# A change to a kernel

A Trainium2 kernel in Tile for eight cores. Each change is traced through the code before it is run; then its result is given, and at the end why.

## The inputs

From the reference program:

~~~python
kernel_name = 'mk_macaron_d1_jaxref_r4_16e6c2'
_drawn_inputs = setup_float32
def setup_float32(seed: int=0):
    np.random.seed(seed)
    _w = jnp.asarray
    def _L0_attn_setup():
        import jax, jax.numpy as jnp
        import numpy as np
        B, T, C = (4, 1024, 256)
        H = 16
        LS = 64
        EPS = 1e-06
        def rmsnorm(x, w):
            xf = x.astype(jnp.float32)
            y = xf * jax.lax.rsqrt(jnp.mean(xf * xf, axis=-1, keepdims=True) + EPS)
            return y.astype(x.dtype) * w
        key = jax.random.key(0)
        k1, k2, k3 = jax.random.split(key, 3)
        x = jax.random.normal(k1, (B, T, C), dtype=jnp.float32)
        w_qkv = jax.random.normal(k2, (C, 3 * C), dtype=jnp.float32) * (1.0 / np.sqrt(C))
        ln_w = jnp.ones((C,), dtype=jnp.float32)
        w_proj = jax.random.normal(k3, (C, C), dtype=jnp.float32) * (1.0 / np.sqrt(C))
        return {'x': x, 'w_qkv': w_qkv, 'ln_w': ln_w, 'w_proj': w_proj}
    _L0_attn_in = _L0_attn_setup()
    def _L0_ffn_setup():
        import jax, jax.numpy as jnp
        import numpy as np
        B, S, H = (4, 512, 256)
        E, K = (8, 2)
        I_R, I_S = (4 * H, 8 * H)
        CAP_FACTOR = 1.25
        SCALE = 1.0
        key = jax.random.key(0)
        ks = jax.random.split(key, 9)
        std = 0.02
        return {'x': jax.random.normal(ks[0], (B, S, H), jnp.float32), 'router_w': std * jax.random.normal(ks[1], (E, H), jnp.float32), 'rg': std * jax.random.normal(ks[2], (E, H, I_R), jnp.float32), 'ru': std * jax.random.normal(ks[3], (E, H, I_R), jnp.float32), 'rd': std * jax.random.normal(ks[4], (E, I_R, H), jnp.float32), 'sg': std * jax.random.normal(ks[5], (H, I_S), jnp.float32), 'su': std * jax.random.normal(ks[6], (H, I_S), jnp.float32), 'sd': std * jax.random.normal(ks[7], (I_S, H), jnp.float32)}
    _L0_ffn_in = _L0_ffn_setup()
    _d = {'L0_attn_x': _L0_attn_in['x'], 'L0_attn_w_qkv': _L0_attn_in['w_qkv'], 'L0_attn_ln_w': _L0_attn_in['ln_w'], 'L0_attn_w_proj': _L0_attn_in['w_proj'], 'L0_ffn_router_w': _L0_ffn_in['router_w'], 'L0_ffn_rg': _L0_ffn_in['rg'], 'L0_ffn_ru': _L0_ffn_in['ru'], 'L0_ffn_rd': _L0_ffn_in['rd'], 'L0_ffn_sg': _L0_ffn_in['sg'], 'L0_ffn_su': _L0_ffn_in['su'], 'L0_ffn_sd': _L0_ffn_in['sd']}
    _x0 = _d['L0_attn_x']
    _d['L0_attn_x'] = jax.random.normal(jax.random.fold_in(jax.random.key(0), 1), (2, 2048, 256), dtype=_x0.dtype)
    del _x0
    return _d
def setup_float32(seed=0):
    import zlib
    import numpy as np
    out = dict(_drawn_inputs(seed))
    spreads = {'L0_attn_ln_w': (1.0, 0.2)}
    factors = {'L0_ffn_router_w': 3.758, 'L0_ffn_rg': 3.293, 'L0_ffn_ru': 3.254, 'L0_ffn_rd': 3.248}
    for name, (base, spread) in spreads.items():
        noise = np.random.default_rng([zlib.crc32(name.encode()), seed]).standard_normal(out[name].shape)
        drawn = base * np.exp(spread * noise) if base else spread * noise
        out[name] = jnp.asarray(drawn.astype(out[name].dtype))
    for name, factor in factors.items():
        out[name] = (out[name] * factor).astype(out[name].dtype)
    return out
def setup_inputs():
    return {k: jnp.asarray(v).astype(jnp.bfloat16) for k, v in setup_float32(0).items()}
~~~

## The kernel

This version passes the check below. Parts that the changes do not touch are left out, as marked.

~~~python
from contextlib import nullcontext
import numpy as np
import ml_dtypes
import concourse.bass as bass
from concourse import mybir
from concourse.replica_groups import get_cc_xor_peer_info
F32 = mybir.dt.float32
BF = mybir.dt.bfloat16
FH = mybir.dt.float16
I32 = mybir.dt.int32
U32 = mybir.dt.uint32
ALU = mybir.AluOpType
ACTF = mybir.ActivationFunctionType
AX = mybir.AxisListType.X
GROUPS = [list(range(8))]
CORE = ("core_a", "core_b", "hbm")
EPS_LN = 1e-5
EPS_ATT = 1e-6
EPS_MOE = float(np.finfo(np.float32).eps)
NEG = -1e30
def input_shard_spec():
    return {
        "L0_attn_x": ("core_a", ("core_b", "hbm"), None),
        "L0_ffn_rg": (CORE, None, None),
        "L0_ffn_ru": (CORE, None, None),
        "L0_ffn_rd": (CORE, None, None),
    }
def _constants():
# ... lines 29 to 37 left out
    before = np.zeros((128, 15, 4, 8), np.float32)
# ... lines 39 to 47 left out
    causal = np.tile(causal1, (1, 8))
# ... lines 49 to 57 left out
    ca = np.concatenate([causal, basel.reshape(128, 1024), np.tile(caust, (1, 4))], axis=1).astype(
# ... lines 59 to 67 left out
    ebase = np.tile(640.0 * e8, 4)
# ... lines 69 to 80 left out
def kernel(tc, ins, outs):
# ... lines 82 to 95 left out
    ):
        with tc.high_priority():
            pid = nc.gpsimd.partition_id()
        xb = pp.tile([128, 4, 256], BF, name="xb")
# ... lines 100 to 102 left out
        cb = cp.tile([128, cb_np.shape[1]], BF, name="cb")
        nc.scalar.dma_start(out=cb[:], in_=cb_d[:, :])
        scr = cp.tile([128, 1], F32, name="scr")
        zeros = cp.tile([128, 512], BF, name="zeros")
        nc.vector.memset(zeros[:], 0.0)
        table = nc.scalar.activation(scr[:], zeros[:, 0:1], ACTF.Silu)
        cf = cp.tile([128, cf_np.shape[1]], F32, name="cf")
        ch = cp.tile([128, ch_np.shape[1]], FH, name="ch")
        lnw = cp.tile([128, 2], BF, name="lnw")
# ... lines 112 to 130 left out
        rw = cp.tile([8, 256], BF, name="rw")
        nc.sync.dma_start(out=rw[:], in_=ins["L0_ffn_router_w"][:, :])
        w_sg = wp.tile([128, 2, 2048], BF, name="w_sg")
        w_su = wp.tile([128, 2, 2048], BF, name="w_su")
        w_sd = wp.tile([128, 16, 256], BF, name="w_sd")
        w_rg = wp.tile([128, 2, 1024], BF, name="w_rg")
        w_ru = wp.tile([128, 2, 1024], BF, name="w_ru")
        w_rd = wp.tile([128, 8, 256], BF, name="w_rd")
        w_qkv = wp.tile([128, 2, 768], BF, name="w_qkv")
        w_pr = wp.tile([128, 2, 256], BF, name="w_pr")
        ca = cp.tile([128, ca_np.shape[1]], BF, name="ca")
# ... lines 142 to 150 left out
        def hold(w, src):
            nc.gpsimd.tensor_copy(w[(slice(0, 1), 0, slice(0, 1))], src)
        def load_routed(src):
            for w, n in ((w_rg, "rg"), (w_ru, "ru"), (w_rd, "rd")):
                hold(w, src)
                nc.sync.dma_start(out=w[:], in_=ins["L0_ffn_" + n][0].rearrange("(k p) i -> p k i", p=128))
        def load_rest(src):
            hold(w_sd, src)
            nc.sync.dma_start(out=w_sd[:], in_=ins["L0_ffn_sd"].rearrange("(k p) i -> p k i", p=128))
            hold(w_qkv, src)
            nc.sync.dma_start(out=w_qkv[:], in_=ins["L0_attn_w_qkv"].rearrange("(k p) i -> p k i", p=128))
            hold(w_pr, src)
            nc.sync.dma_start(out=w_pr[:], in_=ins["L0_attn_w_proj"].rearrange("(k p) i -> p k i", p=128))
            nc.gpsimd.tensor_copy(ca[0:1, 0:1], src)
            nc.sync.dma_start(out=ca[:], in_=ca_d[:, :])
        def warm(n):
            wps = ps.tile([128, 512], F32, name="wps", tag="gu", bufs=6)
            for _ in range(n):
                nc.tensor.matmul(wps[:], zeros[:, 0:128], zeros[:], start=True, stop=True)
        rwT = cp.tile([128, 2, 8], BF, name="rwT")
        rsum = cp.tile([128, 8], F32, name="rsum")
        osel = cp.tile([32, 4], BF, name="osel")
        before = cp.tile([32, 8, 32], BF, name="before")
        def router_setup():
            tp = ps.tile([128, 2, 8], BF, name="tp", tag="tp")
            for k in range(2):
                nc.tensor.transpose(tp[:, k, :], rw[:, k * 128 : (k + 1) * 128], ident[0:8, 0:8])
            nc.vector.tensor_copy(rwT[:], tp[:])
        def router_sums():
            rsp = ps.tile([128, 8], F32, name="rsp", tag="tp")
            for k in range(2):
                nc.tensor.matmul(rsp[:], ones, rwT[:, k, :], start=k == 0, stop=k == 1)
            nc.vector.tensor_copy(rsum[:], rsp[:])
        def core_setup():
            with tc.issue_after(pows[-1].ins):
                nc.gpsimd.tensor_copy(osel[:], oselc[:, bass.ds(pid * 4, 4)])
                nc.gpsimd.tensor_copy(
                    before[:].rearrange("p c x -> p (c x)"), beforec[:, bass.ds((7 - pid) * 32, 256)]
                )
        iotaw = cp.tile([128, 128, 8], FH, name="iotaw")
        hmask = cp.tile([128, 2, 8, 64], FH, name="hmask")
        lnq = cp.tile([128, 2], F32, name="lnq")
        vbd = pp.tile([128, 4, 2, 8, 2, 17], FH, name="vbd")
        every = pp.tile([128, 4, 8, 256], BF, name="every")
        def list_setup():
            nc.vector.tensor_copy(iotaw[:], iota0.unsqueeze(2).broadcast_to((128, 128, 8)))
        def late_setup():
            with tc.issue_after(pows[-1].ins):
                nc.gpsimd.memset(vbd[:], 0.0)
                nc.gpsimd.memset(vbd[0:64, :, :, :, 0, 16:17], 1.0)
                nc.gpsimd.memset(vbd[64:128, :, :, :, 1, 16:17], 1.0)
            nc.vector.tensor_tensor(lnq[:], lnw[:], lnw[:], ALU.mult)
            nc.vector.tensor_scalar(lnq[:], lnq[:], 0.25, None, ALU.mult)
            for k in range(2):
                nc.vector.tensor_scalar(
                    hmask[:, k].rearrange("p h c -> p (h c)"), hmaskc, lnq[:, k : k + 1], None, ALU.mult
                )
# ... lines 208 to 214 left out
        def powm(out_ap, in_ap, n):
            with tc.high_priority():
                pows.append(nc.gpsimd.tensor_tensor(out_ap, in_ap, mhalf[:, 0:n], ALU.pow))
        def ln_stats(xt, mv, tiles):
            for t in tiles:
                st = wk.tile([128, 6], F32, name="st", tag="st", bufs=4)
                nc.vector.bn_stats(st[:], xt[:, t, :])
                nc.vector.bn_aggr(mv[:, t, :], st[:])
        def ln_rstd(mv, rstd, t0, n):
            ve = wk.tile([128, n], F32, name="ve", tag="ve%d" % n, bufs=4)
            nc.vector.tensor_scalar(ve[:], mv[:, t0 : t0 + n, 1], EPS_LN, None, ALU.add)
            powm(rstd[:, t0 : t0 + n], ve[:], n)
        def ln_apply(xt, xln, mv, rstd, t, eng):
            return eng.tensor_scalar(
                xln, xt[:, t, :], mv[:, t, 0:1], rstd[:, t : t + 1], ALU.subtract, ALU.mult
            )
        def transposed(xln, xlnT, t):
            tp = ps.tile([128, 2, 128], FH, name="tp", tag="tp")
            for k in range(2):
                nc.tensor.transpose(tp[:, k, :], xln[:, t, k * 128 : (k + 1) * 128], identh)
            nc.scalar.copy(xlnT[:, :, t * 128 : (t + 1) * 128], tp[:])
        def glu(w_g, w_u, k_it, rhsT, n, hT):
            for it in range(k_it):
                s = slice(it * 128, (it + 1) * 128)
                gu = ps.tile([128, 2, 256], F32, name="gu", tag="gu", bufs=6)
                for w, o in ((w_g, gu[:, 0, :n]), (w_u, gu[:, 1, :n])):
                    for k in range(2):
                        nc.tensor.matmul(o, w[:, k, s], rhsT[:, k, :n], start=k == 0, stop=k == 1)
                a = wk.tile([128, 512], F32, name="a", tag="silu", bufs=5)
                nc.scalar.activation(a[:, :n], gu[:, 0, :n], ACTF.Silu)
                last = nc.vector.tensor_tensor(hT[:, it, :n], gu[:, 1, :n], a[:, :n], ALU.mult)
            return last
        def ffn(layer, xt, xln, xlnT, mv, rstd, xraw=None, front=None):
            L = str(layer)
            rows = nc.dram_tensor("rows" + L, (128, 8, 1024), FH)
            eo = nc.dram_tensor("eo" + L, (8, 128, 1280), BF)
            b48 = (128, 4, 8)
            b248 = (128, 2, 4, 8)
            lg = wk.tile([128, 4, 8], F32, name="lg")
            mx = pp.tile([128, 4, 8], F32, name="mx", tag="mx")
            is01 = pp.tile([128, 2, 4, 8], F32, name="is01", tag="is01")
            selT = pp.tile([32, 128], BF, name="selT", tag="selT")
            selA = pp.tile([32, 8, 128], BF, name="selA", tag="selA")
            hS = pp.tile([128, 16, 512], BF, name="hS", tag="hS")
            xg = pp.tile([128, 5, 256], FH, name="xg", tag="xg")
            idx = wk.tile([128, 2, 4], I32, name="idx")
            wv = wk.tile([128, 2, 4], F32, name="wv")
            d = {}
            def router_logits():
                lp = ps.tile([128, 4, 8], F32, name="lp", tag="tp")
                for t in range(4):
                    ts = slice(t * 128, (t + 1) * 128)
                    for k in range(2):
                        src = xlnT if xraw is None else xraw
                        nc.tensor.matmul(lp[:, t, :], src[:, k, ts], rwT[:, k, :], start=k == 0, stop=k == 1)
                d["lp"] = lp
            def router_offset():
                mw = wk.tile([128, 4, 8], F32, name="mw")
                nc.vector.tensor_tensor(
                    mw[:], mv[:, :, 0:1].broadcast_to(b48), rsum[:].unsqueeze(1).broadcast_to(b48), ALU.mult
                )
                d["mw"] = mw
            def router_top2():
# ... lines 278 to 281 left out
                mi = wk.tile([128, 4, 8], U32, name="mi")
# ... lines 283 to 292 left out
                sel = wk.tile([128, 4, 8], BF, name="sel")
                d["sel"] = sel
                nc.vector.tensor_tensor(sel[:], is01[:, 0], is01[:, 1], ALU.add)
            def selection_transposed():
                sel = d["sel"]
                sT = ps.tile([32, 128], F32, name="sT", tag="tp")
                nc.tensor.matmul(sT[:], sel[:].rearrange("p t e -> p (t e)"), ident, start=True, stop=True)
                nc.vector.tensor_copy(selT[:], sT[:])
# ... lines 301 to 317 left out
            def own_column():
                op = ps.tile([128, 8, 4], F32, name="op", tag="tp")
                for c in range(8):
                    nc.tensor.matmul(op[:, c, :], selA[:, c, :], osel[:], start=True, stop=True)
                own = wk.tile([128, 32], BF, name="own")
                nc.vector.tensor_copy(own[:], op[:].rearrange("p c t -> p (c t)"))
                d["own"] = own
            def own_places():
                own = d["own"]
                pp2 = ps.tile([128, 2, 32], F32, name="pp2", tag="tp")
                nc.tensor.matmul(pp2[:, 0, :], ones, own[:], start=True, stop=True)
                nc.tensor.matmul(pp2[:, 1, :], tri2, own[:], start=True, stop=True)
                scn = wk.tile([128, 32], F32, name="scn")
                nc.vector.tensor_tensor_scan(scn[:], scanm, pp2[:, 0, :], 0.0, ALU.mult, ALU.add)
                val = wk.tile([128, 32], I32, name="val")
                nc.vector.scalar_tensor_tensor(val[:], scn[:], 4095.0, pp2[:, 1, :], ALU.add, ALU.add)
                lo_i = wk.tile([128, 32], I32, name="lo_i")
                nc.vector.tensor_scalar(lo_i[:], val[:], 127, None, ALU.bitwise_and)
                hi = wk.tile([128, 32], I32, name="hi")
                nc.vector.tensor_scalar(hi[:], val[:], 7, None, ALU.arith_shift_right)
                lo = wk.tile([128, 32], FH, name="lo")
                nc.vector.tensor_copy(lo[:], lo_i[:])
                hoh = wk.tile([128, 5, 32], FH, name="hoh")
# ... lines 341 to 347 left out
                rh = wk.tile([128, 5, 32], FH, name="rh")
                nc.vector.tensor_tensor(rh[:], hoh[:], rowid.unsqueeze(1).broadcast_to(b532), ALU.mult)
                d["lo"], d["rh"] = lo, rh
                d["lp2"] = ps.tile([128, 5], F32, name="lp2", tag="tp")
            def one_hot(jb):
                oh = wk.tile([128, 128, 8], FH, name="oh", tag="oh", bufs=4)
                nc.vector.tensor_tensor(
                    oh[:],
                    iotaw[:],
                    d["lo"][:, jb * 8 : jb * 8 + 8].unsqueeze(1).broadcast_to((128, 128, 8)),
                    ALU.is_equal,
                )
                d["oh", jb] = oh
            def place(jb):
                for j in range(8 * jb, 8 * jb + 8):
                    nc.tensor.matmul(
                        d["lp2"][:], d["oh", jb][:, :, j % 8], d["rh"][:, :, j], start=j == 0, stop=j == 31
                    )
            def fetch():
                lst = wk.tile([128, 5], I32, name="lst")
# ... lines 368 to 379 left out
            def pe(it, c0=0, n=512, eng=None):
                s = slice(it * 128, (it + 1) * 128)
                if n == 256:
                    gu = ps.tile([128, 2, 256], F32, name="gu", tag="gu", bufs=6)
                    g, u = gu[:, 0, :], gu[:, 1, :]
                else:
                    g = ps.tile([128, 512], F32, name="g", tag="gu", bufs=6)[:]
                    u = ps.tile([128, 512], F32, name="u", tag="gu", bufs=6)[:]
                for w, o in ((w_sg, g), (w_su, u)):
                    for k in range(2):
                        nc.tensor.matmul(o, w[:, k, s], xlnT[:, k, c0 : c0 + n], start=k == 0, stop=k == 1)
                a = wk.tile([128, 512], F32, name="a", tag="silu", bufs=5)
                silus.append(nc.scalar.activation(a[:, :n], g, ACTF.Silu))
                if eng is not None:
                    us = wk.tile([128, 256], F32, name="us", tag="us", bufs=3)
# ... lines 395 to 398 left out
            def mul(it, c0=0, n=512):
                if (it, c0) not in ua:
                    return
                u, a = ua.pop((it, c0))
                nc.vector.scalar_tensor_tensor(hS[:, it, c0 : c0 + n], u, 0.5, a[:, :n], ALU.mult, ALU.mult)
            def token_scale():
                ms = wk.tile([128, 4], F32, name="ms")
                nc.vector.tensor_tensor(ms[:], rstd[:], rstd[:], ALU.mult)
                nc.vector.tensor_tensor(ms[:], ms[:], mv[:, :, 1], ALU.mult)
                nc.vector.tensor_scalar(ms[:], ms[:], EPS_MOE, None, ALU.add)
                r2 = wk.tile([128, 4], F32, name="r2")
                powm(r2[:], ms[:], 4)
                d["r2"] = r2
            def combine_weights():
                r2 = d["r2"]
                if xraw is not None:
                    nc.vector.tensor_tensor(r2[:], r2[:], rstd[:], ALU.mult)
                dd = wk.tile([128, 4], F32, name="dd")
                nc.vector.tensor_tensor(dd[:], mx[:, :, 0], mx[:, :, 1], ALU.subtract)
                nc.vector.tensor_tensor(dd[:], dd[:], r2[:], ALU.mult)
                th = wk.tile([128, 4], F32, name="th")
                nc.scalar.activation(th[:], dd[:], ACTF.Tanh, scale=0.5)
                hw = wk.tile([128, 2, 4], F32, name="hw")
                d["th"], d["hw"] = th, hw
            def carry():
                cap = ps.tile([32, 128], F32, name="cap", tag="tp")
                for c in range(8):
                    nc.tensor.matmul(cap[:], before[:, c, :], selA[:, c, :], start=c == 0, stop=c == 7)
                d["cap"] = cap
            def token_places():
                th, hw = d["th"], d["hw"]
                nc.vector.tensor_scalar(hw[:, 0], th[:], 0.25, 0.25, ALU.mult, ALU.add)
                nc.vector.tensor_scalar(hw[:, 1], th[:], -0.25, 0.25, ALU.mult, ALU.add)
                car = wk.tile([32, 1], F32, name="car")
                nc.vector.tensor_reduce(car[:], d["cap"][:], AX, ALU.add)
                posT = wk.tile([32, 128], F32, name="posT")
                nc.vector.tensor_tensor_scan(posT[:], onesf[0:32, :], selT[:], car[:], ALU.mult, ALU.add)
                posh = wk.tile([32, 128], FH, name="posh")
                nc.vector.tensor_scalar(posh[:], posT[:], -1.0, 1000.0, ALU.add, ALU.min)
                d["posh"] = posh
            def token_index():
                pt2 = ps.tile([128, 32], FH, name="pt2", tag="tp")
                nc.tensor.transpose(pt2[:], d["posh"][:], identh[0:32, 0:32])
                po = wk.tile([128, 32], I32, name="po")
                nc.vector.tensor_copy(po[:], pt2[:])
                hio = wk.tile([128, 32], I32, name="hio")
                nc.vector.tensor_scalar(hio[:], po[:], 7, None, ALU.arith_shift_right)
                va = wk.tile([128, 4, 8], F32, name="va")
                nc.vector.tensor_scalar(va[:].rearrange("p t e -> p (t e)"), po[:], 640.0, None, ALU.is_lt)
                r1 = wk.tile([128, 32], F32, name="r1")
                nc.vector.scalar_tensor_tensor(r1[:], hio[:], -639.0, ebase, ALU.mult, ALU.add)
                va2 = wk.tile([128, 2, 4, 8], F32, name="va2")
                nc.vector.tensor_tensor(va2[:], is01[:], va[:].unsqueeze(1).broadcast_to(b248), ALU.mult)
                ro = wk.tile([128, 4, 8], F32, name="ro")
# ... lines 453 to 455 left out
                vs = wk.tile([128, 2, 4], F32, name="vs")
                nc.vector.tensor_reduce(vs[:], va2[:], AX, ALU.add)
                rr = wk.tile([128, 2, 4, 8], F32, name="rr")
                nc.vector.tensor_tensor(rr[:], va2[:], ro[:].unsqueeze(1).broadcast_to(b248), ALU.mult)
                nc.vector.tensor_tensor(wv[:], d["hw"][:], vs[:], ALU.mult)
                idxf = wk.tile([128, 2, 4], F32, name="idxf")
# ... lines 462 to 466 left out
            def ahead(n, lag=3, eng=None):
                for _ in range(n):
                    pe(*half[done[0]], eng=eng)
                    done[0] += 1
                    behind(lag)
            def behind(lag):
                while done[1] < done[0] - lag:
                    mul(*half[done[1]])
                    done[1] += 1
# ... lines 476 to 561 left out
            def down(t, ks=range(16)):
                if ks[0] == 0:
                    acc[t] = ps.tile([128, 256], F32, name="dp", tag="gu", bufs=6)
# ... lines 565 to 574 left out
            def own_tokens():
                token_places()
                token_index()
                for t in range(4):
                    for i in range(2):
                        nc.gpsimd.tensor_scalar(wdiag[:, t, i, :], identh, wv[:, i, t : t + 1], None, ALU.mult)
            wdiag = pp.tile([128, 4, 2, 128], FH, name="wdiag", tag="wdiag")
            eos = pp.tile([128, 5, 256], BF, name="eos", tag="eos")
# ... lines 583 to 586 left out
            ) as cc:
                for ch_, (i0, ni) in enumerate(chunks):
                    n = ni * 128
                    xgT = wk.tile([128, 2, 256], FH, name="xgT", tag="xgT")
                    tp = ps.tile([128, 2, 256], FH, name="tp", tag="tp")
# ... lines 592 to 599 left out
                    hR = wk.tile([128, 8, 256], BF, name="hR", tag="hR")
                    last = glu(w_rg, w_ru, 8, xgT, n, hR)
                    for i in range(ni):
                        ep = ps.tile([128, 256], F32, name="ep", tag="gu", bufs=6)
# ... lines 604 to 621 left out
            def gather(t, only=None, yg=None):
                if yg is None:
                    yg = wk.tile([128, 2, 256], BF, name="yg", tag="yg", bufs=4)
                for i in range(2) if only is None else (only,):
                    gather_one(yg, i, t)
                return yg
            def gather_one(yg, i, t):
                nc.gpsimd.indirect_dma_start(
                    out=yg[:, i, :],
                    out_offset=None,
                    in_=eo_v,
                    in_offset=bass.IndirectOffsetOnAxis(ap=idx[:, i, t : t + 1], axis=0),
                )
            def combine(t, yg):
                for i in range(2):
                    nc.tensor.matmul(acc[t][:], wdiag[:, t, i, :], yg[:, i, :], start=False, stop=i == 1)
                return acc[t]
            def rest(n):
                ahead(min(n, total - done[0]), 1)
                behind(0)
            yield gather, combine, down, rest
        def tile_steps(t, h, xt, xnew, xlnT2):
# ... lines 644 to 656 left out
            xl = wk.tile([128, 1, 256], FH, name="xl", bufs=4)
            st = wk.tile([128, 6], F32, name="st", tag="st", bufs=4)
            ve = wk.tile([128, 1], F32, name="ve", tag="ve1", bufs=4)
# ... lines 660 to 675 left out
            tp = ps.tile([128, 2, 128], FH, name="tp", tag="tp")
# ... lines 677 to 679 left out
            xT = wk.tile([128, 2, 256], FH, name="xT", bufs=4)
# ... lines 681 to 686 left out
            qk = ps.tile([128, 512], F32, name="qk", tag="gu", bufs=6)
# ... lines 688 to 690 left out
            ssq = wk.tile([128, 2], F32, name="ssq", bufs=4)
            sqj = wk.tile([128, 256], BF, name="sqj", bufs=4)
# ... lines 693 to 697 left out
            rqk = wk.tile([128, 2], F32, name="rqk", bufs=4)
            nc.vector.tensor_scalar(ssq[:], ssq[:], 1.0 / 256, EPS_ATT, ALU.mult, ALU.add)
            yield "rqk", "G", 664, (("ssq",),), None, ()
            powm(rqk[:], ssq[:], 2)
            qn = wk.tile([128, 256], FH, name="qn", bufs=3)
            kn = wk.tile([128, 256], FH, name="kn", bufs=3)
            yield "qn", "D", 392, (("rqk",),), None, ()
            nc.vector.tensor_scalar(qn[:], qk[:, 0:256], rqk[:, 0:1], None, ALU.mult)
            yield "kn", "A", 358, (("qn",),), None, ("qk%d" % t,)
            nc.scalar.activation(kn[:], qk[:, 256:512], ACTF.Copy, scale=rqk[:, 1:2])
            yield "tq", "P", 264, (("kn",), ("qn",)), ("tp", "tq%d" % t), ()
            tq = ps.tile([128, 4, 128], FH, name="tq", tag="tp")
            for i in range(4):
                nc.tensor.transpose(
                    tq[:, i, :], (qn, kn)[i // 2][:, i % 2 * 128 : i % 2 * 128 + 128], identh
                )
            yield "qT", "A", 478, (("tq",),), None, ("tq%d" % t,)
            qkT = wk.tile([128, 4, 128], FH, name="qkT", bufs=4)
            nc.scalar.copy(qkT[:], tq[:])
            kbd = wk.tile([128, 2, 2, 8, 64], FH, name="kbd", bufs=3)
            nm = wk.tile([128, 16], F32, name="nm", bufs=4)
            S, ST = {}, {}
            h.update(kbd=kbd, qkT=qkT, ST=ST)
            for k in range(2):
                yield "kb%d" % k, "D", 602, (("qT",),), None, ()
                shape = (128, 2, 8, 64)
                nc.vector.tensor_tensor(
                    kbd[:, k],
                    qkT[:, 2 + k, :].rearrange("p (g c) -> p g c", g=2).unsqueeze(2).broadcast_to(shape),
                    hmask[:, k].unsqueeze(1).broadcast_to(shape),
                    ALU.mult,
                )
                yield "S%d" % k, "P", 700, (("kb%d" % k,),), ("gu", "S%d%d" % (k, t)), ()
                S[k] = ps.tile([128, 512], F32, name="S", tag="gu", bufs=6)
                nc.tensor.matmul(S[k][:], ident, causal, start=True, stop=False, skip_group_check=True)
                for g in range(2):
                    nc.tensor.matmul(
                        S[k][64 * g : 64 * g + 64, :],
                        qkT[:, k, 64 * g : 64 * g + 64],
                        kbd[:, k, g].rearrange("p h c -> p (h c)"),
                        start=False,
                        stop=True,
                        skip_group_check=True,
                    )
            for k in range(2):
                yield "nm%d" % k, "D", 598, (("S%d" % k,),), None, ("S%d%d" % (k, t),)
                nc.vector.tensor_reduce(
                    nm[:, 8 * k : 8 * k + 8], S[k][:].rearrange("p (h c) -> p h c", c=64), AX, ALU.max, negate=True
                )
            nmb = wk.tile([128, 2, 16], BF, name="nmb", bufs=4)
            yield "nb", "D", 290, (("nm1",), ("nm0",)), None, ()
            nc.vector.tensor_copy(nmb[:, 0, :], nm[:])
            nc.vector.tensor_tensor(nmb[:, 1, :], nm[:], nmb[:, 0, :], ALU.subtract)
            yield "nt", "P", 66, (("nb",),), ("tp", "nt%d" % t), ()
            nt = ps.tile([128, 128], F32, name="nt", tag="tp")
            nc.tensor.matmul(nt[64:96, :], nmb[:].rearrange("p a h -> p (a h)"), ident, start=True, stop=True)
            yield "ca", "A", 158, (("nt",),), None, ("nt%d" % t,)
            nc.scalar.copy(baser[64:96, t, :], nt[64:96, :])
            PT = wk.tile([128, 8, 128], FH, name="PT", bufs=3)
            for k in range(2):
                yield "U%d" % k, "P", 264, (("ca",), ("T%d" % k,)), None, ()
                for a in range(4):
                    nc.tensor.matmul(
                        ST[k][:, a, :], basel[:, 4 * k + a, :], baser[0:96, t, :], start=False, stop=True,
                        skip_group_check=True,
                    )
                yield "e%d" % k, "A", 478, (("U%d" % k,),), None, ("T%d%d" % (k, t),)
                nc.scalar.activation(PT[:, 4 * k : 4 * k + 4, :], ST[k][:], ACTF.Exp)
            if t == 3:
                nc.scalar.activation(scr[:], PT[:, 0, 0:1], ACTF.Silu)
            yield "yp", "P", 357, (("e0",), ("e1",), ("vb",)), ("gu", "yp%d" % t), ()
            yp = ps.tile([128, 8, 34], F32, name="yp", tag="gu", bufs=6)
            for a in range(8):
                for g in range(2):
                    nc.tensor.matmul(
                        yp[64 * g : 64 * g + 64, a, :],
                        PT[:, a, 64 * g : 64 * g + 64],
                        vbd[:, t, g, a].rearrange("p h d -> p (h d)"),
                        start=True,
                        stop=True,
                    )
            ypv = yp[:].rearrange("p a (h d) -> p (a h) d", h=2)
            rec = wk.tile([128, 16], F32, name="rec", bufs=4)
            yield "rec", "D", 165, (("yp",),), None, ()
            nc.vector.reciprocal(rec[:], ypv[:, :, 16])
            y = wk.tile([128, 16, 16], FH, name="y", bufs=4)
            yield "y", "D", 335, (("rec",),), None, ("yp%d" % t,)
            nc.vector.tensor_tensor(
                y[:], ypv[:, :, 0:16], rec[:].unsqueeze(2).broadcast_to((128, 16, 16)), ALU.mult
            )
            yield "ty", "P", 132, (("y",),), ("tp", "ty%d" % t), ()
            ty = ps.tile([128, 2, 128], FH, name="ty", tag="tp")
            yf = y[:].rearrange("p h d -> p (h d)")
            for k in range(2):
                nc.tensor.transpose(ty[:, k, :], yf[:, k * 128 : (k + 1) * 128], identh)
            yield "yT", "A", 264, (("ty",),), None, ("ty%d" % t,)
            yT = wk.tile([128, 2, 128], FH, name="yT", bufs=4)
            nc.scalar.copy(yT[:], ty[:])
            yield "op", "P", 262, (("yT",),), ("gu", "op%d" % t), ()
            op = ps.tile([128, 256], F32, name="op", tag="gu", bufs=6)
            for k in range(2):
                nc.tensor.matmul(op[:], yT[:, k, :], w_pr[:, k, :], start=k == 0, stop=k == 1)
            yield "x2", "D", 335, (("op",), ("x1",)), None, ("op%d" % t,)
            nc.vector.tensor_tensor(xnew[:, t, :], op[:], xt[:, t, :], ALU.add)
            st2 = wk.tile([128, 6], F32, name="st", tag="st", bufs=4)
            ve2 = wk.tile([128, 1], F32, name="ve", tag="ve1", bufs=4)
            yield "st2", "D", 331, (("x2",),), None, ()
            nc.vector.bn_stats(st2[:], xnew[:, t, :])
            yield "mv2", "D", 75, (("st2",),), None, ()
            nc.vector.bn_aggr(mvf[:, t, :], st2[:])
            yield "ve2", "D", 70, (("mv2",),), None, ()
            nc.vector.tensor_scalar(ve2[:], mvf[:, t : t + 1, 1], EPS_LN, None, ALU.add)
            yield "rs2", "G", 505, (("ve2",),), None, ()
            powm(rsf[:, t : t + 1], ve2[:], 1)
            yield "xm", "D", 323, (("rs2",),), None, ()
            ln_apply(xnew, xln[1][:, t, :], mvf, rsf, t, nc.vector)
            yield "tm", "P", 132, (("xm",),), ("tp", "tm%d" % t), ()
            tp2 = ps.tile([128, 2, 128], FH, name="tp", tag="tp")
            for k in range(2):
                nc.tensor.transpose(tp2[:, k, :], xln[1][:, t, k * 128 : (k + 1) * 128], identh)
            yield "xm2", "A", 264, (("tm",),), None, ("tm%d" % t,)
            nc.scalar.copy(xlnT2[:, :, t * 128 : (t + 1) * 128], tp2[:])
        def tile_copy(t, h, xt):
            yield "x1", "A", 264, (("xl",),), None, ("acc%d" % t,)
            nc.scalar.copy(xt[:, t, :], h["xp"][:])
        def tile_values(t, h):
            yield "vp", "P", 524, (("xT",),), ("gu", "vp%d" % t), ()
            vp = ps.tile([128, 2, 256], F32, name="vp", tag="gu", bufs=6)
            for g in range(2):
                for k in range(2):
                    nc.tensor.matmul(
                        vp[:, g, :],
                        h["xT"][:, k, g * 128 : (g + 1) * 128],
                        w_qkv[:, k, 512:768],
                        start=k == 0,
                        stop=k == 1,
                    )
            yield "vb", "A", 528, (("vp",),), None, ("vp%d" % t,)
            vv = vp[:].rearrange("p g (a h d) -> p (g a) h d", h=2, d=16)
            for hp in range(2):
                r = slice(64 * hp, 64 * hp + 64)
                nc.scalar.copy(
                    vbd[r, t, :, :, hp, 0:16].rearrange("p g a d -> p (g a) d"), vv[r, :, hp, :]
                )
        def tile_scores(t, h):
            for k in range(2):
                yield "T%d" % k, "P", 264, (("kb%d" % k,),), ("gu", "T%d%d" % (k, t)), ()
                ST = ps.tile([128, 4, 128], F32, name="ST", tag="gu", bufs=6)
                h["ST"][k] = ST
                for a in range(4):
                    for g in range(2):
                        nc.tensor.matmul(
                            ST[:, a, 64 * g : 64 * g + 64],
                            h["kbd"][:, k, g, 2 * a : 2 * a + 2, :].rearrange("p h c -> p (h c)"),
                            h["qkT"][:, k, 64 * g : 64 * g + 64],
                            start=a == 0 and g == 0,
                            stop=False,
                            skip_group_check=True,
                        )
        def interleave(streams, free, done, live):
            late = {"PA": 197, "PD": 193, "DP": 165, "DD": 60, "DG": 155, "GD": 70, "AP": 179, "AD": 141,
                    "AA": 60, "GA": 100, "DA": 128, "PP": 30, "GP": 100}
            room = {"gu": 6, "tp": 2}
            freed = {"gu": [0] * (room["gu"] - len(live)), "tp": [0, 0]}
            kind = {key: "gu" for key in live}
            heads = {}
            seen = 0
            for i, (gen, wait, _) in enumerate(streams):
                heads[i] = next(gen, None)
            while any(h is not None for h in heads.values()):
                best = None
                for i, h in heads.items():
                    if h is None:
                        continue
                    name, eng, ns, needs, takes, frees = h
                    start = free[eng]
                    for need in needs:
                        key = (streams[i][2], need[0])
                        if key not in done:
                            key = need[0]
                        if key not in done:
                            start = None
                            break
                        end, by = done[key]
                        start = max(start, end + (need[1] if len(need) > 1 else late.get(by + eng, 150)))
                    if start is None:
                        continue
                    if takes is not None:
                        if not freed[takes[0]]:
                            continue
                        start = max(start, min(freed[takes[0]]) + 150)
                    rank = (start + streams[i][1], i)
                    if best is None or rank < best[0]:
                        best = (rank, i, start)
                _, i, start = best
                name, eng, ns, needs, takes, frees = heads[i]
                if takes is not None:
                    freed[takes[0]].remove(min(freed[takes[0]]))
                    kind[takes[1]] = takes[0]
                free[eng] = start + ns
                i_ns = streams[i][2]
                done[(i_ns, name)] = (start + ns, eng)
                if (i_ns, name) in ((3, "e1"), (1, "xm2")):
                    seen += 1
                    if seen == 2:
                        done["*z"] = (start + ns, eng)
                if name[0] == "*":
                    done[name[1:]] = (start + ns, eng)
                for key in frees:
                    freed[kind[key]].append(start + ns)
                heads[i] = next(streams[i][0], None)
        x1 = pp.tile([128, 4, 256], F32, name="x1")
        x2 = pp.tile([128, 4, 256], F32, name="x2")
        x3 = pp.tile([128, 4, 256], BF, name="x3")
        xln = [pp.tile([128, 4, 256], FH, name="xln%d" % i) for i in range(2)]
        xlnT = [pp.tile([128, 2, 512], FH, name="xlnT%d" % i) for i in range(2)]
        mv = [pp.tile([128, 4, 2], F32, name="mv%d" % i) for i in range(3)]
        rstd = [pp.tile([128, 4], F32, name="rstd%d" % i) for i in range(3)]
        xraw = pp.tile([128, 2, 512], BF, name="xraw")
        def raw_transposed(t0, t1):
            for t in range(t0, t1):
                tp = ps.tile([128, 2, 128], BF, name="tp", tag="tp")
                for k in range(2):
                    nc.tensor.transpose(tp[:, k, :], xb[:, t, k * 128 : (k + 1) * 128], ident)
                nc.scalar.copy(xraw[:, :, t * 128 : (t + 1) * 128], tp[:])
        def start():
            warm(4)
            for h in range(2):
                ln_stats(xb, mv[0], range(2 * h, 2 * h + 2))
                ln_rstd(mv[0], rstd[0], 2 * h, 2)
            raw_transposed(0, 2)
            warm(1)
            router_setup()
            raw_transposed(2, 4)
            list_setup()
            router_sums()
        def normalise0(t0, t1):
            for t in range(t0, t1):
                ln_apply(xb, xln[0][:, t, :], mv[0], rstd[0], t, nc.vector)
        def transposed0(t0, t1):
            for t in range(t0, t1):
                transposed(xln[0], xlnT[0], t)
        gather0, combine0, down0, rest0 = next(ffn(0, xb, xln[0], xlnT[0], mv[0], rstd[0], xraw, (start, normalise0, transposed0)))
        x1p = {}
        yg0 = {t: gather0(t) for t in range(2)}
        with tc.manual_schedule(engines={mybir.EngineType.PE}):
            down0(0)
            down0(1)
            rest0(32)
        second = ffn(1, x2, xln[1], xlnT[1], mv[2], rstd[2])
        next(second)
        def first_rest():
            for t in range(2, 4):
                for i, ks in enumerate((range(5), range(5, 11), range(11, 16))):
                    name = ("*dp%d" if i == 2 else "dp%%d%d" % i) % t
                    yield name, "P", 750, (), ("gu", "acc%d" % t) if i == 0 else None, ()
                    down0(t, ks)
        def second_ahead():
            for i in range(8):
                yield "z%d" % i, "P", 525, (("*z",),), None, ()
                second.send(1)
        engines = {
            mybir.EngineType.PE,
            mybir.EngineType.DVE,
            mybir.EngineType.Activation,
            mybir.EngineType.Pool,
        }
        hs = [{} for _ in range(4)]
        with tc.manual_schedule(engines=engines):
            interleave(
                [(tile_steps(t, hs[t], x1, x2, xlnT[1]), 0, t) for t in range(4)]
                + [(tile_copy(t, hs[t], x1), 200, t) for t in range(4)]
                + [(tile_values(t, hs[t]), 100, t) for t in range(4)]
                + [(tile_scores(t, hs[t]), 100, t) for t in range(4)]
                + [(first_rest(), 200, 4), (second_ahead(), 200, 5)],
                {"P": 61550, "A": 61900, "D": 62500, "G": 61540},
                {"g0": (61000, "G"), "g1": (62900, "G")},
                ("acc0", "acc1"),
            )
        gather1, combine1, down1, rest1 = second.send(0)
        ov = out.rearrange("b s c -> (b s) c").rearrange("(r t p) c -> p t r c", r=8, p=128)
        order = tc.manual_schedule
        both = {mybir.EngineType.PE, mybir.EngineType.DVE}
        def finish_tile(t, yg):
            xp = combine1(t, yg)
            nc.vector.tensor_tensor(x3[:, t, :], xp[:], x2[:, t, :], ALU.add)
        def deliver(tiles):
            n = len(tiles)
            own = every[:, tiles[0] : tiles[-1] + 1]
            with tc.collective(replica_groups=GROUPS, shared_outs=[own], sems=n, stream="out%d" % tiles[0]) as cc:
                for arm in tc.SwitchCoreId([mybir.EngineType.Pool, mybir.EngineType.SP], n=256):
                    rank = arm.logical % 8
                    peer = get_cc_xor_peer_info(arm.logical, rank, node_id_4=arm.node_id_4)
                    for i, t in enumerate(tiles):
                        cc.remote_dma(
                            every[:, t, rank, :],
                            x3[:, t, :],
                            remote_sem=cc.sems[i],
                            pid=peer.peer_pid,
                            routing_id=peer.peer_routing_id,
                            dma_engine_mask=peer.peer_dma_mask,
                        )
                    if rank == 0:
                        total = 0
                        for r in range(8):
                            src = get_cc_xor_peer_info(arm.logical + r, r, node_id_4=arm.node_id_4)
                            total += src.peer_dma_mask.bit_count()
                        for i, t in enumerate(tiles):
                            cc.wait_inc(cc.sems[i], total, acquire=[every[:, t]])
                        for t in tiles:
                            for h in range(2):
                                rs = slice(4 * h, 4 * h + 4)
                                nc.sync.dma_start(out=ov[:, t, rs], in_=every[:, t, rs])
        ygs = {t: gather1(t) for t in range(3)}
        with order(engines=both):
            down1(0)
            down1(1)
            rest1(32)
            finish_tile(0, ygs[0])
            down1(2)
        deliver([0])
        ygs[3] = gather1(3)
        with order(engines=both):
            finish_tile(1, ygs[1])
            down1(3)
            finish_tile(2, ygs[2])
            finish_tile(3, ygs[3])
        deliver([1, 2, 3])
~~~

## The check

Each version is built for the chip and then run in the instruction-level simulator with its race detector on. The run must end, and the outputs must be finite and agree with the reference within bounds. A version can fail by a data race, a semaphore race, a deadlock, NaN or inf, wrong values, a read of memory that it has not written, or a refusal by the build. The simulator fills memory that was never written with NaN and refuses most reads of bytes that still belong to an earlier tile. Tile gives a tile its slot at its first write; tiles of one tag take their slots in the order in which the code first writes them, while other ready work may be reordered; a deadlock over slots is found when the kernel is built.

## Change 1, to the kernel above

~~~diff
--- before.py
+++ after.py
@@ -965,7 +965,7 @@
         hs = [{} for _ in range(4)]
         with tc.manual_schedule(engines=engines):
             interleave(
-                [(tile_steps(t, hs[t], x1, x2, xlnT[1]), 0, t) for t in range(4)]
+                [(tile_steps(t, hs[t], x1, x2, xlnT[1]), 300 - 100 * t, t) for t in range(4)]
                 + [(tile_copy(t, hs[t], x1), 200, t) for t in range(4)]
                 + [(tile_values(t, hs[t]), 100, t) for t in range(4)]
                 + [(tile_scores(t, hs[t]), 100, t) for t in range(4)]
~~~

### Trace

1. One hunk. The rank bias of the four `tile_steps` streams changes from 0 to `300 - 100 * t`: tile 0 gets 300, tile 1 200, tile 2 100, tile 3 0. No buffer, shape, semaphore or index is edited. What moves is emission order on PE, DVE, Activation and Pool inside `manual_schedule`, and with it the order of first writes for tags `gu`, `tp`, `kbd`, `PT`, `qn` and `kn`.

2. How the bias acts. `start = max(free[eng], ...)` and `rank = (start + streams[i][1], i)`. When two heads are ready on a busy engine, their starts are equal and the bias decides, then the index. Other streams keep theirs: copies and `first_rest` 200, values and scores 100, `second_ahead` 200.

3. First PE picks, with `"P": 61550`. The opening lines of `tile_steps` are partly left out; its first PE step appears to be the combine into `acc[t]`, gated by `g0` or `g1`. Tile 0: G to P adds 100, 61000 + 100 = 61100, so start 61550 and rank 61850. `dp20`: start 61550, rank 61750. The down step wins; before, tile 0 had rank 61550 and won. PE is then free at 62300: tile 0 ranks 62600, `dp21` 62500. At 63050: tile 0 ranks 63350, tile 1 (ready at 63000) 63250, `*dp2` 63250; tile 1 wins on index.

4. Middle picks. `*dp2`, `dp30`, `dp31` and `*dp3` each rank at free + 200 against tile 0's free + 300, so all precede it. That is six steps of 750 plus tile 1's PE work, so tile 0 starts near 66 µs or later, about 3 µs behind tile 1. Afterwards it loses every tie to every stream, on all four engines.

5. Slots in the model. Can the greedy loop run out? `gu` has 6, of which `acc0` and `acc1` are live, then `acc2` and `acc3`. `acc0` now stays until tile 0's late `x1`, leaving fewer for tile 1, though `acc1` returns at its own `x1`. `S0` is held until `nm0`, which comes after `S1` in the stream. The scores stream, at 100, can take `T0` and `T1` ahead of `S1` of tiles 0 and 1. Two tiles holding S0, T0 and T1 would fill all six; then `best` stays None and its unpacking raises. The printed durations put tile 1 well ahead, so this is possible but not shown.

6. Three-slot tags. `kbd` has `bufs=3` for four tiles. The fourth first write needs S0, S1, T0 and T1 of one of the three earlier users to finish first. The first user is now tile 1, ahead by several microseconds, with its T steps at bias 100. No cycle emerges from the printed order.

7. The `*z` gate. Code: `if (i_ns, name) in ((3, "e1"), (1, "xm2"))`, and at `seen == 2`, `done["*z"]`. It names tile 1's `xm2` and not tile 0's. Then `second.send(1)` should reach `ahead`, whose `pe` reads `xlnT[:, k, c0 : c0 + n]`. The body behind `send` is left out; the `n == 256` branch and the gate on tile 1 indicate c0 = 0, columns 0 to 255, which are tiles 0 and 1.

8. Who writes columns 0 to 127? Only `xm2` of tile 0: `nc.scalar.copy(xlnT2[:, :, t * 128 : (t + 1) * 128], tp2[:])`. Does it still precede `z0`? Under the old bias tile 0 led tile 1, so the gate implied it. Now tile 1 starts near 63 µs; its roughly forty steps with their latencies reach `xm2` near 83 µs. Tile 3 starts near 66 µs with bias 0 and reaches `e1` before that. Tile 0 starts no earlier than tile 3, at the lowest priority, so its `xm2` is last. `z0` at rank start + 200 also beats tile 0's PE steps.

9. Consequence. A PE matmul of `z0` is emitted before the write of columns 0 to 127. Dependencies follow program order, so the later copy becomes a write after the read and nothing makes the matmul wait. `xlnT1` is a persistent tile with no earlier writer there, hence NaN. It passes through Silu and the product into `hS`, then `down1(0)`, which contracts those columns into tile 0's rows.

10. Other movements: the Silu into `scr` at `t == 3` now comes amid other tiles' Exp. The Trainium skill's ScalarE page says the back end places a table load before every activation needing one, so this costs time only.

11. Weighing: the early read at `z0` follows from the printed biases and gate, subject to the unseen `send`. A slot dead end at build is the weaker rival. The forecast is NaN from unwritten columns of `xlnT1`.

Verdict before the run: it produces NaN or inf (chance of passing: 17 in 100).

### Result

The version read memory that it had not written, or went out of bounds.

~~~text
concourse.bass_interp.WorkerFailure: Worker process crashed during simulation: 1 (exit code 1), 2 (exit code 1), 3 (exit code 1), 4 (exit code 1), 5 (exit code 1), 6 (exit code 1), 7 (exit code 1), 8 (exit code 1)
Worker 1 raised RuntimeError: Attempt to read data for sbuf tensor xlnT1_160 (id: 38) accessed memory that's partially uninitialized
(The other workers' errors are in this exception's `raised`, and on stderr.)
~~~

## Trying a fix

Steps 7 to 9 found it: `z0` reads `xlnT1` before tile 0's `xm2`. Worker 1's `xlnT1_160` (id 38), "partially uninitialized", is that tile; all eight workers fail. The gate must also count tile 0's `xm2`, which leaves the new biases in place.

~~~diff
--- before.py
+++ after.py
@@ -898,7 +898,7 @@
                 i_ns = streams[i][2]
                 done[(i_ns, name)] = (start + ns, eng)
-                if (i_ns, name) in ((3, "e1"), (1, "xm2")):
+                if (i_ns, name) in ((3, "e1"), (0, "xm2"), (1, "xm2")):
                     seen += 1
-                    if seen == 2:
+                    if seen == 3:
                         done["*z"] = (start + ns, eng)
                 if name[0] == "*":
~~~

With `seen == 3`, no `second.send(1)` is traced before both `xm2` copies have written columns 0 to 255, so each read gets its dependency. No new tile is added. The `z` steps move later, when fewer `gu` slots should be held, and the muls lag them as before. What remains is a left-out body behind `send` that likely reads only those columns, or a second order fault that the stopped simulation hid. A pass is likely. Chance of passing: 88 in 100.

The patched version passed the check.

The message names the tensor, not the reader or the columns. The patch changes only the gate, so the pass bears out that the `z` steps must follow tile 0's `xm2`; it does not show which of them made the refused read. The patched version was not run on a chip. The patch cures the fault and keeps all four biases. That the `send` body reads only columns 0 to 255 stays a guess at left-out lines, which the pass supports but does not show.

## Why change 1 failed

Inside `manual_schedule` the order in which `interleave` advances the streams is program order, and Tile makes a read wait only for writes emitted before it. Before the change, bias 0 for every `tile_steps` stream kept tile 0 ahead, so tile 1's `xm2` implied tile 0's.

A run on a chip would be harmed: the copy, emitted later, waits for the matmul's read, so the matmul would take leftover SBUF bytes, and they would reach `hS`.

The trace in hindsight. The trace had the cause right but not quite the outcome. Steps 7 to 9 decide it.

Step 9, "hence NaN. It passes through Silu", step 11, "The forecast is NaN", and the verdict, "it produces NaN or inf", are false: the simulator refused the read itself with a RuntimeError, before any value spread.

Step 3 recounts: 61850 against 61750, 62600 against 62500, then 63350 against 63250 twice. Step 4's six steps give 61550 + 4500 = 66050.

Steps 3, 7 and 8 rested on unseen lines (the body behind `send`, the column order, the opening of `tile_steps`) and step 8 on an estimate of 83 µs.

The run settles step 5's doubt: the build completed, so no slot dead end arose. The patched version keeps the biases and has neither that nor any harm from step 10's Silu that the check could see.

To carry over. When stream priorities in a hand-ordered schedule change, check that every gate names each producer its consumers read, or names a step that must be emitted after that producer, and not just the one that used to finish last.
